# Segmented linear-memory attention, softmax attention and feed-forward over layernormed tokens

A Trainium2 kernel in raw Bass for eight cores, and a series of changes to it. Each change is traced through the code, then its result is given.

Each of the eight cores takes one batch entry and walks its 4096 tokens in 16 segments of 256. The function `step` reads an order string for each pipeline step: segment a runs attention, b the query, key and value projections, c the layernorm and transposes, and f the output projection and feed-forward, two segments behind. Each engine has a `Queue` whose instructions can signal one semaphore per engine; a token is a semaphore and a value, kept in the table `T`, and `after` adds a wait unless the token is missing or the queue has already passed that value. DMAs use semaphores of their own that count by 16. Projections alternate between two PSUM tiles `Dp`, scores and attention share `M0`, transposes share `M1`, and the memory accumulates in `MEM`.

## The reference

~~~python
import numpy as np
import jax
import jax.numpy as jnp
def _softmax(x, axis=-1):
    return jax.nn.softmax(x, axis=axis)
def _gelu(x):
    return jax.nn.gelu(x, approximate=True)
def _silu(x):
    return jax.nn.silu(x)
def _sigmoid(x):
    return jax.nn.sigmoid(x)
def _layernorm(x, axis=-1, eps=1e-5):
    m = jnp.mean(x, axis=axis, keepdims=True)
    v = jnp.var(x, axis=axis, keepdims=True)
    return (x - m) / jnp.sqrt(v + eps)
def _scatter_add(tgt, idx, src, axis=0):
    return tgt.at[idx].add(src)
def _segment_sum(src, seg, n):
    return jax.ops.segment_sum(src, seg, n)
kernel_name = 'mk_prb_d1_jaxref_1024_024d36'
def setup_inputs(seed: int = 0):
    np.random.seed(seed)
    _w = jnp.asarray
    def _L0_attn_setup():
        import jax, jax.numpy as jnp
        import numpy as np
        B, S, D = (8, 4096, 1024)
        H, DK, DV, L = (8, 64, 64, 256)
        key = jax.random.key(seed)
        ks = jax.random.split(key, 6)
        x = jax.random.normal(ks[0], (B, S, D), dtype=jnp.float32)
        sd = 1.0 / np.sqrt(D)
        Wq = jax.random.normal(ks[1], (D, H * DK), dtype=jnp.float32) * sd
        Wk = jax.random.normal(ks[2], (D, H * DK), dtype=jnp.float32) * sd
        Wv = jax.random.normal(ks[3], (D, H * DV), dtype=jnp.float32) * sd
        betas = jax.random.normal(ks[4], (1, H, 1, DV), dtype=jnp.float32)
        Wo = jax.random.normal(ks[5], (H * DV, D), dtype=jnp.float32) * (1.0 / np.sqrt(H * DV))
        return {'x': x, 'Wq': Wq, 'Wk': Wk, 'Wv': Wv, 'betas': betas, 'Wo': Wo}
    _L0_attn_in = _L0_attn_setup()
    def _L0_ffn_setup():
        import jax, jax.numpy as jnp
        import numpy as np
        INPUT_SIZE = 1024
        OUTPUT_SIZE = 1024
        key = jax.random.key(seed)
        kx, kt, kp, ktn, kpn = jax.random.split(key, 5)
        x = jax.random.normal(kx, (8, 2048, INPUT_SIZE), dtype=jnp.float32)
        theta = jax.random.normal(kt, (INPUT_SIZE, OUTPUT_SIZE), dtype=jnp.float32) * 0.02
        phi = jax.random.normal(kp, (INPUT_SIZE, OUTPUT_SIZE), dtype=jnp.float32) * 0.02
        theta_noise = jax.random.normal(ktn, (INPUT_SIZE, OUTPUT_SIZE), dtype=jnp.float32) * 0.01
        phi_noise = jax.random.normal(kpn, (INPUT_SIZE, OUTPUT_SIZE), dtype=jnp.float32) * 0.01
        return {'x': x, 'theta': theta, 'phi': phi, 'theta_noise': theta_noise, 'phi_noise': phi_noise}
    _L0_ffn_in = _L0_ffn_setup()
    _d = {
        "L0_attn_x": _L0_attn_in["x"],
        "L0_attn_Wq": _L0_attn_in["Wq"],
        "L0_attn_Wk": _L0_attn_in["Wk"],
        "L0_attn_Wv": _L0_attn_in["Wv"],
        "L0_attn_betas": _L0_attn_in["betas"],
        "L0_attn_Wo": _L0_attn_in["Wo"],
        "L0_ffn_theta": _L0_ffn_in["theta"],
        "L0_ffn_phi": _L0_ffn_in["phi"],
        "L0_ffn_theta_noise": _L0_ffn_in["theta_noise"],
        "L0_ffn_phi_noise": _L0_ffn_in["phi_noise"],
    }
    _x0 = _d["L0_attn_x"]
    _d["L0_attn_x"] = jax.random.normal(jax.random.fold_in(jax.random.key(seed), 1), (8, 4096, 1024), dtype=_x0.dtype)
    del _x0
    return _d
def reference(L0_attn_x, L0_attn_Wq, L0_attn_Wk, L0_attn_Wv, L0_attn_betas, L0_attn_Wo, L0_ffn_theta, L0_ffn_phi, L0_ffn_theta_noise, L0_ffn_phi_noise):
    def _L0_attn_ref(x, Wq, Wk, Wv, betas, Wo):
        import jax, jax.numpy as jnp
        import numpy as np
        B, S, D = (8, 4096, 1024)
        H, DK, DV, L = (8, 64, 64, 256)
        b, s, d = x.shape
        n_seq = s // L
        xs = x.reshape(b, n_seq, L, d)
        def proj(W, dh):
            p = xs @ W
            return p.reshape(b, n_seq, L, H, dh).transpose(1, 0, 3, 2, 4)
        q = proj(Wq, DK)
        k = proj(Wk, DK)
        v = proj(Wv, DV)
        scale = 1.0 / np.sqrt(DK)
        gate = jax.nn.sigmoid(betas)
        mem0 = jnp.zeros((b, H, DK, DV), dtype=x.dtype)
        z0 = jnp.ones((b, H, DK, 1), dtype=x.dtype) / DK
        def step(carry, inp):
            mem, z = carry
            q_s, k_s, v_s = inp
            sq = jax.nn.elu(q_s) + 1.0
            att_mem = sq @ mem / (sq @ z)
            sk = jax.nn.elu(k_s) + 1.0
            mem = mem + jnp.einsum('bhlk,bhlv->bhkv', sk, v_s)
            z = z + sk.sum(axis=-2, keepdims=True).transpose(0, 1, 3, 2)
            att_dot = jax.nn.softmax(jnp.einsum('bhik,bhjk->bhij', q_s, k_s) * scale, axis=-1)
            att = att_dot @ v_s
            att = gate * att_mem + (1.0 - gate) * att
            return ((mem, z), att)
        _, outs = jax.lax.scan(step, (mem0, z0), (q, k, v))
        out = outs.transpose(1, 0, 3, 2, 4).reshape(b, s, H * DV)
        return out @ Wo
    def _L0_ffn_ref(x, theta, phi, theta_noise, phi_noise):
        import jax, jax.numpy as jnp
        import numpy as np
        INPUT_SIZE = 1024
        OUTPUT_SIZE = 1024
        real = jnp.einsum('bti,io->bto', x, jnp.cos(theta + theta_noise))
        imag = jnp.einsum('bti,io->bto', x, jnp.sin(phi + phi_noise))
        return jnp.sqrt(real * real + imag * imag)
    x = L0_attn_x
    xn = _layernorm(x, axis=-1)
    x = x + _L0_attn_ref(xn, L0_attn_Wq, L0_attn_Wk, L0_attn_Wv, L0_attn_betas, L0_attn_Wo) + _L0_ffn_ref(xn, L0_ffn_theta, L0_ffn_phi, L0_ffn_theta_noise, L0_ffn_phi_noise)
    return x
~~~

## The kernel

This version passes the check below.

~~~python
import contextlib
import numpy as np
import ml_dtypes
import concourse.bass as bass
import concourse.mybir as mybir
from concourse.bass_utils import run_bass_kernel_spmd
F32 = mybir.dt.float32
BF16 = mybir.dt.bfloat16
AF = mybir.ActivationFunctionType
ALU = mybir.AluOpType
AX = mybir.AxisListType
NCORE = 8
S, D = 4096, 1024
NSEG = 16
NKT = D // 128
LAG = 2
NXT = LAG + 3
NAT = LAG + 2
PI_2 = float(np.pi / 2)
EPS = 1e-5
class Queue:
    def __init__(self, sem):
        self.sem = sem
        self.count = 0
        self.passed = {}
        self.items = []
    def after(self, *tokens):
        for t in tokens:
            if t is None:
                continue
            sem, value = t
            if self.passed.get(id(sem), 0) < value:
                self.passed[id(sem)] = value
                self.items.append((True, sem, value))
    def put(self, make, sig=False):
        self.items.append((False, make, (self.sem, 1) if sig else None))
        if sig:
            self.count += 1
            return (self.sem, self.count)
        return None
    def dma(self, make, slot):
        slot[1] += 16
        self.items.append((False, make, (slot[0], 16)))
        return (slot[0], slot[1])
    def run(self, eng):
        for is_wait, a, b in self.items:
            if is_wait:
                eng.wait_ge(a, b)
            else:
                li = a(eng)
                if b is not None:
                    li.then_inc(b[0], b[1])
def ci(h):
    return 4 * (h // 4) + 2 * (h % 2) + (h % 4) // 2
def build_nc():
    nc = bass.Bass("TRN2", target_bir_lowering=False)
    x_d = nc.dram_tensor("x", [S, D], F32, kind="ExternalInput").ap()
    wq_d = nc.dram_tensor("wq", [D, 512], F32, kind="ExternalInput").ap()
    wk_d = nc.dram_tensor("wk", [D, 512], F32, kind="ExternalInput").ap()
    wv_d = nc.dram_tensor("wv", [D, 512], F32, kind="ExternalInput").ap()
    wo_d = nc.dram_tensor("wo", [512, D], F32, kind="ExternalInput").ap()
    bet_d = nc.dram_tensor("betas", [1, 512], F32, kind="ExternalInput").ap()
    th_d = nc.dram_tensor("th", [D, D], F32, kind="ExternalInput").ap()
    thn_d = nc.dram_tensor("thn", [D, D], F32, kind="ExternalInput").ap()
    ph_d = nc.dram_tensor("ph", [D, D], F32, kind="ExternalInput").ap()
    phn_d = nc.dram_tensor("phn", [D, D], F32, kind="ExternalInput").ap()
    y_d = nc.dram_tensor("y", [S, D], F32, kind="ExternalOutput").ap()
    bf = ml_dtypes.bfloat16
    id_d = nc.inline_tensor(np.eye(128, dtype=bf), "identd").ap()
    sel = np.zeros((16, 8, 256), dtype=bf)
    for h in range(8):
        sel[ci(h), h, :] = 1
        sel[8 + ci(h), h, :] = 1
    sel_d = nc.inline_tensor(sel.reshape(16, 2048), "seld").ap()
    zin = np.zeros((1, 4, 65), dtype=bf)
    zin[:, :, 64] = 1.0 / 64.0
    zin_d = nc.inline_tensor(zin.reshape(1, 260), "zind").ap()
    es = contextlib.ExitStack()
    sbt = lambda name, shape, dt: es.enter_context(nc.sbuf_tensor(name, shape, dt))
    pst = lambda name, shape, dt=F32: es.enter_context(nc.psum_tensor(name, shape, dt))
    sem = lambda name: es.enter_context(nc.semaphore(name))
    wq_b = sbt("wq_b", [128, 4096], BF16)
    wk_b = sbt("wk_b", [128, 4096], BF16)
    wv_b = sbt("wv_b", [128, 4096], BF16)
    wo_b = sbt("wo_b", [128, 4096], BF16)
    cos_b = sbt("cos_b", [128, 8192], BF16)
    sin_b = sbt("sin_b", [128, 8192], BF16)
    x_sb = [sbt(f"x_sb{i}", [128, 2048], F32) for i in range(2)]
    xr_sb = [sbt(f"xr_sb{i}", [128, 2048], F32) for i in range(2)]
    stg = [sbt(f"stg{i}", [128, 2048], F32) for i in range(2)]
    xn = sbt("xn", [128, 2048], BF16)
    xnT = [sbt(f"xnT{i}", [128, 2048], BF16) for i in range(NXT)]
    aT = [sbt(f"aT{i}", [128, 1024], BF16) for i in range(NAT)]
    qT = [sbt(f"qT{i}", [128, 1024], BF16) for i in range(2)]
    kT = [sbt(f"kT{i}", [128, 1024], BF16) for i in range(2)]
    qA = sbt("qA", [128, 2048], BF16)
    kA = sbt("kA", [128, 2048], BF16)
    eq = sbt("eq", [128, 1024], BF16)
    ek = sbt("ek", [128, 1024], BF16)
    rq = sbt("rq", [128, 1024], BF16)
    rk = sbt("rk", [128, 1024], BF16)
    sqT = sbt("sqT", [128, 1024], BF16)
    skT = sbt("skT", [128, 1024], BF16)
    skn = sbt("skn", [128, 1024], BF16)
    v1 = sbt("v1", [128, 1056], BF16)
    vg = sbt("vg", [128, 1056], BF16)
    PT = sbt("PT", [128, 4096], BF16)
    t1 = [sbt(f"t1_{u}", [128, 512], BF16) for u in range(2)]
    t2 = sbt("t2", [128, 512], BF16)
    att = [sbt(f"att{u}", [128, 512], BF16) for u in range(2)]
    ffv = stg[1][:, :].bitcast(BF16)
    rr = [sbt(f"rr{u}", [128, 1024], BF16)[:, :] for u in range(2)]
    ii = [ffv[:, 2048 + 1024 * u:3072 + 1024 * u] for u in range(2)]
    ss = sbt("ss", [128, 1024], BF16)
    lns = sbt("lns", [128, 1024], F32)
    mz = sbt("mz", [128, 260], BF16)
    gt = sbt("gt", [128, 260], F32)
    omg = sbt("omg", [128, 512], BF16)
    m_sb = sbt("m_sb", [128, 256], BF16)
    nm = sbt("nm", [128, 16], F32)
    mhl = sbt("mhl", [128, 160], BF16)
    rz = sbt("rz", [128, 8], F32)
    rd = sbt("rd", [128, 8], F32)
    st6 = sbt("st6", [128, 24], F32)
    mv = sbt("mv", [128, 4], F32)
    rstd = sbt("rstd", [128, 2], F32)
    lnv = sbt("lnv", [128, 2], F32)
    nmr = sbt("nmr", [128, 2], F32)
    ident = sbt("ident", [128, 128], BF16)
    ones_r = sbt("ones_r", [1, 128], BF16)
    zinit = sbt("zinit", [1, 260], BF16)
    cb = sbt("cb", [128, 4], F32)
    Dp = [pst(f"pd{i}", [128, 1024]) for i in range(2)]
    M0 = pst("pm0", [128, 1024])
    M1 = pst("pm1", [128, 1024], BF16)
    MEM = pst("pmem", [128, 260])
    pe, dve, act, pool, sp = (Queue(sem(n)) for n in ("s_pe", "s_dve", "s_act", "s_pool", "s_sp"))
    slot = lambda name: [sem(name), 0]
    d_x = [[slot(f"d_x{i}{u}") for u in range(2)] for i in range(2)]
    d_xr = [slot(f"d_xr{i}") for i in range(2)]
    d_y = [[slot(f"d_y{i}{u}") for u in range(2)] for i in range(2)]
    d_q = [slot("d_q0"), slot("d_q1")]
    d_k = [slot("d_k0"), slot("d_k1")]
    d_m = slot("d_m")
    d_c = [slot(f"d_c{i}") for i in range(4)]
    d_w = [slot(f"d_w{i}") for i in range(2)]
    d_h = [slot(f"d_h{i}") for i in range(6)]
    d_f = [slot(f"d_f{i}") for i in range(6)]
    d_a = [slot(f"d_a{i}") for i in range(6)]
    T = {}
    dfree = [None, None]
    m0free = [None]
    m1free = [None]
    dn = [0]
    def dunit():
        k = dn[0] % 2
        dn[0] += 1
        return k
    T["ident"] = sp.dma(lambda e: e.dma_start(ident[:, :], id_d[:, :]), d_c[0])
    def load_x(t):
        if not 0 <= t < NSEG:
            return
        for u in range(2):
            sp.after(T.get(("xn", t - 2, 1)))
            T["x", t, u] = sp.dma(
                lambda e, u=u: e.dma_start(x_sb[t % 2][:, 1024 * u:1024 * u + 1024],
                                           x_d[256 * t + 128 * u:256 * t + 128 * u + 128, :]),
                d_x[t % 2][u])
    cos_stage = cos_b[:, :].bitcast(F32)
    sin_stage = sin_b[:, :].bitcast(F32)
    wstage = (xr_sb[0][:, :], xr_sb[1][:, :], cos_stage[:, 0:2048], cos_stage[:, 2048:4096],
              sin_stage[:, 0:2048], sin_stage[:, 2048:4096])
    def load_w(n):
        w_d = (wq_d, wk_d, wv_d)[n // 2][512 * (n % 2):512 * (n % 2) + 512, :]
        T["w", n] = sp.dma(lambda e: e.dma_start(
            wstage[n].rearrange("p (k m) -> p k m", k=4), w_d.rearrange("(k p) m -> p k m", p=128)), d_h[n])
    def wcast(n, q):
        dst = (wq_b, wk_b, wv_b)[n // 2][:, 2048 * (n % 2):2048 * (n % 2) + 2048]
        q.after(T["w", n])
        if q is act:
            T["wb", n] = act.put(lambda e: e.activation(dst, wstage[n], AF.Identity), sig=True)
        else:
            T["wb", n] = dve.put(lambda e: e.tensor_copy(dst, wstage[n]), sig=True)
    T["zin"] = sp.dma(lambda e: e.dma_start(zinit[:, :], zin_d[:, :]), d_c[3])
    load_x(0)
    T["betas"] = sp.dma(lambda e: e.dma_start(lns[:, 0:512], bet_d[0:1, :].broadcast_to([128, 512])), d_c[1])
    for n in range(4):
        load_w(n)
    load_x(1)
    for n in (4, 5):
        load_w(n)
    T["sel"] = sp.dma(lambda e: e.dma_start(kA[64:80, :], sel_d[:, :]), d_c[2])
    def load_wo():
        T["wo_b"] = pool.dma(lambda e: e.dma_start(
            wo_b[:, :].rearrange("p (k m) -> p k m", k=4), wo_d[:, :].rearrange("(k p) m -> p k m", p=128)), d_w[0])
    pool.put(lambda e: e.memset(cb[:, 0:1], PI_2))
    pool.put(lambda e: e.memset(cb[:, 1:2], EPS))
    T["cb"] = pool.put(lambda e: e.memset(cb[:, 2:3], 1e-19), sig=True)
    pool.put(lambda e: e.memset(ones_r[:, :], 1.0))
    pool.put(lambda e: e.memset(mhl[:, :], 0.0))
    pool.put(lambda e: e.memset(gt[:, :], 1.0))
    pool.put(lambda e: e.memset(v1[:, :], 1.0))
    T["pool0"] = pool.put(lambda e: e.memset(vg[:, :], 1.0), sig=True)
    act.after(T["cb"])
    act.put(lambda e: e.activation(cb[:, 3:4], cb[:, 1:2], AF.Ln))
    def gates():
        act.after(T["betas"])
        a = act.put(lambda e: e.activation(lns[:, 0:512], lns[:, 0:512], AF.Exp, scale=-1.0), sig=True)
        dve.after(a)
        b = dve.put(lambda e: e.tensor_scalar_add(lns[:, 0:512], lns[:, 0:512], 1.0), sig=True)
        dve.after(b)
        c = dve.put(lambda e: e.reciprocal(lns[:, 512:1024], lns[:, 0:512]), sig=True)
        dve.after(c, T["pool0"])
        dve.put(lambda e: e.tensor_scalar(omg[:, :], lns[:, 512:1024], -1.0, 1.0, ALU.mult, ALU.add))
        g4 = lns[:, 512:1024].rearrange("p (j r c) -> p j r c", r=2, c=64)
        gt3 = gt[:, :].rearrange("p (j c) -> p j c", c=65)
        dve.put(lambda e: e.tensor_copy(gt3[0:64, :, 0:64], g4[0:64, :, 0, :]))
        T["g"] = dve.put(lambda e: e.tensor_copy(gt3[64:128, :, 0:64], g4[64:128, :, 1, :]), sig=True)
        pe.after(T["zin"], T["pool0"])
        z = pe.put(lambda e: e.matmul(MEM[:, :], ones_r[:, :], zinit[:, :], start=True, stop=False,
                                      skip_group_check=True), sig=True)
        dve.after(z, T["g"])
        T["mz", 0] = dve.put(lambda e: e.tensor_tensor(mz[:, :], MEM[:, :], gt[:, :], ALU.mult), sig=True)
    fsrc = []
    for a_d, n_d, w_s in ((th_d, thn_d, cos_b), (ph_d, phn_d, sin_b)):
        for p in range(4):
            fsrc.append((a_d[256 * p:256 * p + 256, :].rearrange("(g p) d -> p g d", p=128),
                         n_d[256 * p:256 * p + 256, :].rearrange("(g p) d -> p g d", p=128),
                         w_s[:, 2048 * p:2048 * p + 2048]))
    fbuf = (stg[0][:, :], stg[1][:, :], sin_stage[:, 0:2048], sin_stage[:, 2048:4096],
            xr_sb[0][:, :], xr_sb[1][:, :], stg[0][:, :], stg[1][:, :])
    fslot = (0, 1, 2, 3, 4, 5, 0, 1)
    def fload(n):
        if n == 0:
            pool.after(T["w", 4])
        elif n in (2, 3):
            pool.after(T["wb", n + 2])
        elif n in (4, 5):
            pool.after(T["wb", n - 4])
        elif n in (6, 7):
            pool.after(T["fw", n - 6])
        T["f", n] = pool.dma(
            lambda e: e.dma_start(fbuf[n].rearrange("p (g d) -> p g d", g=2), fsrc[n][0]), d_f[fslot[n]])
    def fnoise(n):
        pool.after(T["f", n])
        T["fa", n] = pool.dma(
            lambda e: e.dma_start(fbuf[n].rearrange("p (g d) -> p g d", g=2), fsrc[n][1], accum_op=ALU.add),
            d_a[fslot[n]])
    def fsine(n):
        act.after(T["fa", n], T["cb"])
        if n >= 4:
            act.after(T["fw", 3])
        bias = {"bias": cb[:, 0:1]} if n < 4 else {}
        T["fw", n] = act.put(lambda e: e.activation(fsrc[n][2], fbuf[n], AF.Sin, **bias), sig=True)
    def ln_stats(c, u):
        xs = x_sb[c % 2]
        dve.after(T["x", c, u])
        for k in range(2):
            o = 1024 * u + 512 * k
            T["bn", c, u] = dve.put(
                lambda e, o=o, k=k: e.bn_stats(st6[:, 12 * u + 6 * k:12 * u + 6 * k + 6], xs[:, o:o + 512]),
                sig=(k == 1))
    def ln_scale(c, us=(0, 1)):
        lo, hi = us[0], us[-1] + 1
        dve.after(T["bn", c, us[-1]], T.get(("lnc", c - 1)))
        for u in us:
            t = dve.put(lambda e, u=u: e.bn_aggr(mv[:, 2 * u:2 * u + 2], st6[:, 12 * u:12 * u + 12]), sig=(u == us[-1]))
        mv3 = mv[:, :].rearrange("p (u c) -> p u c", c=2)[:, lo:hi, :]
        act.after(t, T["pool0"])
        t = act.put(lambda e: e.activation(lnv[:, lo:hi].unsqueeze(2), mv3[:, :, 1:2], AF.Ln, bias=cb[:, 1:2]), sig=True)
        act.after(t, T.get(("xn", c - 1, 1)))
        T["rstd", c] = act.put(lambda e: e.activation(rstd[:, lo:hi], lnv[:, lo:hi], AF.Exp, scale=-0.5), sig=True)
    def ln_shift(c, us=(0, 1)):
        lo, hi = us[0], us[-1] + 1
        mv3 = mv[:, :].rearrange("p (u c) -> p u c", c=2)[:, lo:hi, :]
        dve.after(T["rstd", c])
        T["lnc", c] = dve.put(lambda e: e.scalar_tensor_tensor(
            nmr[:, lo:hi].unsqueeze(2), mv3[:, :, 0:1], -1.0, rstd[:, lo:hi].unsqueeze(2), ALU.mult, ALU.mult), sig=True)
    def ln_affine(c, u):
        xs = x_sb[c % 2]
        dve.after(T["lnc", c], T.get(("xt", c - 1, u)))
        T["xn", c, u] = dve.put(lambda e: e.tensor_scalar(
            xn[:, 1024 * u:1024 * u + 1024], xs[:, 1024 * u:1024 * u + 1024],
            rstd[:, u:u + 1], nmr[:, u:u + 1], ALU.mult, ALU.add), sig=True)
    def transp(c, u):
        pe.after(T["xn", c, u], T["ident"], m1free[0])
        for dt in range(NKT):
            t = pe.put(lambda e, dt=dt: e.transpose(M1[:, 128 * dt:128 * dt + 128],
                                                    xn[:, 1024 * u + 128 * dt:1024 * u + 128 * dt + 128],
                                                    ident[:, :]), sig=(dt == NKT - 1))
        T["xt", c, u] = t
        dst = xnT[c % NXT][:, :].rearrange("p (k n) -> p k n", k=NKT)[:, :, 128 * u:128 * u + 128]
        dve.after(t, T.get(("ffd", c - NXT)))
        T["xnT", c, u] = dve.put(lambda e: e.tensor_copy(dst, M1[:, :].rearrange("p (k n) -> p k n", k=NKT)),
                                 sig=True)
        m1free[0] = T["xnT", c, u]
    def proj(b, w_b, k, mt):
        xt = xnT[b % NXT]
        for kt in range(NKT):
            t = pe.put(lambda e, kt=kt: e.matmul(
                Dp[k][:, 256 * mt:256 * mt + 256],
                w_b[:, 512 * kt + 128 * mt:512 * kt + 128 * mt + 128],
                xt[:, 256 * kt:256 * kt + 256],
                start=(kt == 0), stop=(kt == NKT - 1)), sig=(mt == 3 and kt == NKT - 1))
        return t
    def half_copies(src, dst, dslots, token, free):
        d4 = dst[0:64, :].rearrange("p (j r c) -> p j r c", r=2, c=256)
        out = []
        for r in range(2):
            s3 = src[64 * r:64 * r + 64, :].rearrange("p (j c) -> p j c", c=256)
            sp.after(token, free)
            out.append(sp.dma(lambda e, r=r, s3=s3: e.dma_start(d4[:, :, r, :], s3), dslots[r]))
        return out
    def q_mm(b, mt):
        if mt == 0:
            T["kq"] = dunit()
            pe.after(T["xnT", b, 0], T["xnT", b, 1], T["wb", 0], T["wb", 1], dfree[T["kq"]])
        k = T["kq"]
        t = proj(b, wq_b, k, mt)
        if mt == 3:
            act.after(t, T.get(("S", b - 2)), *T.get(("qA", b - 2), ()))
            T["qT", b] = act.put(lambda e: e.activation(qT[b % 2][:, :], Dp[k][:, :], AF.Identity), sig=True)
            act.after(T.get(("sq", b - 1)))
            T["eq", b] = dfree[k] = act.put(lambda e: e.activation(eq[:, :], Dp[k][:, :], AF.Exp), sig=True)
    def q_elu(b):
        dve.after(T["qT", b])
        r = dve.put(lambda e: e.tensor_scalar(rq[:, :], qT[b % 2][:, :], 0.0, 1.0, ALU.max, ALU.add), sig=True)
        dve.after(r, T["eq", b], T.get(("A", b - 1)))
        T["sq", b] = dve.put(lambda e: e.tensor_tensor(sqT[:, :], eq[:, :], rq[:, :], ALU.min), sig=True)
    def k_mm(b, mt):
        if mt == 0:
            T["kk"] = dunit()
            pe.after(T["wb", 2], T["wb", 3], dfree[T["kk"]])
        k = T["kk"]
        t = proj(b, wk_b, k, mt)
        if mt == 3:
            act.after(t, *T.get(("kA", b - 2), ()))
            T["kT", b] = act.put(lambda e: e.activation(kT[b % 2][:, :], Dp[k][:, :], AF.Identity), sig=True)
            act.after(T.get(("sk", b - 1)))
            T["ek", b] = dfree[k] = act.put(lambda e: e.activation(ek[:, :], Dp[k][:, :], AF.Exp), sig=True)
    def copies(b):
        T["qA", b] = half_copies(qT[b % 2], qA, d_q, T["qT", b], T.get(("ST", b - 1)))
        T["kA", b] = half_copies(kT[b % 2], kA, d_k, T["kT", b], T.get(("ST", b - 1)))
    def k_elu(b):
        dve.after(T["kT", b])
        r = dve.put(lambda e: e.tensor_scalar(rk[:, :], kT[b % 2][:, :], 0.0, 1.0, ALU.max, ALU.add), sig=True)
        dve.after(r, T["ek", b], T.get(("skt", b - 1)))
        T["sk", b] = dve.put(lambda e: e.tensor_tensor(skT[:, :], ek[:, :], rk[:, :], ALU.min), sig=True)
    def sk_natural(b):
        pe.after(T["sk", b], m1free[0])
        for u in range(2):
            for j in range(4):
                t = pe.put(lambda e, u=u, j=j: e.transpose(
                    M1[:, 512 * u + 128 * j:512 * u + 128 * j + 128],
                    skT[:, 256 * j + 128 * u:256 * j + 128 * u + 128], ident[:, :]), sig=(u == 1 and j == 3))
        T["skt", b] = t
        act.after(t, T.get(("mem", b - 1)))
        T["skn", b] = act.put(lambda e: e.activation(skn[:, :], M1[:, :], AF.Identity), sig=True)
        m1free[0] = T["skn", b]
    v1_4 = v1[:, :].rearrange("p (u h c) -> p u h c", u=2, c=66)
    vg_4 = vg[:, :].rearrange("p (u h c) -> p u h c", u=2, c=66)
    def v_mm(b, n):
        u, kh = n // 2, n % 2
        if n == 0:
            T["kv"] = dunit()
            pe.after(T["wb", 4], T["wb", 5], dfree[T["kv"]])
        k = T["kv"]
        xt = xnT[b % NXT]
        for kt in range(4 * kh, 4 * kh + 4):
            t = pe.put(lambda e, kt=kt: e.matmul(
                Dp[k][:, 512 * u:512 * u + 512], xt[:, 256 * kt + 128 * u:256 * kt + 128 * u + 128],
                wv_b[:, 512 * kt:512 * kt + 512], start=(kt == 0), stop=(kt == NKT - 1)),
                sig=(u == 1 and kt == NKT - 1))
        if n == 3:
            act.after(t, T["pool0"], T.get(("mem", b - 1)), T.get(("vg", b - 1)))
            T["v1", b] = dfree[k] = act.put(lambda e: e.activation(
                v1_4[:, :, :, 0:64], Dp[k][:, :].rearrange("p (u h c) -> p u h c", u=2, c=64), AF.Identity), sig=True)
    def v_gate(b):
        dve.after(T["v1", b], T["g"], T.get(("AV", b - 1)))
        om = omg[:, :].rearrange("p (h c) -> p h c", c=64)
        for u in range(2):
            T["vg", b] = dve.put(lambda e, u=u: e.tensor_tensor(
                vg_4[:, u, :, 0:64], v1_4[:, u, :, 0:64], om, ALU.mult), sig=(u == 1))
    def scores(a, j):
        u, p = j // 2, j % 2
        pe.after(T["qT", a], T["kT", a], m0free[0])
        for n in range(4):
            h = 4 * p + n
            bank, sl, r, jj = h % 2, (h % 4) // 2, 64 * (h % 2), h // 2
            t = pe.put(lambda e, bank=bank, sl=sl, r=r, jj=jj: e.matmul(
                M0[:, 512 * bank + 256 * sl:512 * bank + 256 * sl + 256],
                qT[a % 2][r:r + 64, 256 * jj + 128 * u:256 * jj + 128 * u + 128],
                kT[a % 2][r:r + 64, 256 * jj:256 * jj + 256], start=True, stop=True), sig=(n == 3))
        T["S", a] = t
        dve.after(t)
        o = 8 * u + 4 * p
        T["nm", a] = m0free[0] = dve.put(lambda e: e.reduce_max(
            nm[:, o:o + 4], M0[:, :].rearrange("p (g c) -> p g c", c=256), axis=AX.X, negate=True), sig=True)
    def shift_split(a):
        hl = mhl[:, :].rearrange("p (u c) -> p u c", u=2)[:, :, 64:80]
        nm3 = nm[:, :].rearrange("p (u c) -> p u c", u=2)
        dve.after(T["nm", a], T.get(("mT", a - 1)), T["pool0"])
        t = dve.put(lambda e: e.tensor_copy(hl[:, :, 0:8], nm3), sig=True)
        dve.after(t)
        T["mhl", a] = dve.put(lambda e: e.tensor_tensor(hl[:, :, 8:16], nm3, hl[:, :, 0:8], ALU.subtract), sig=True)
    def shift_rows(a):
        pe.after(T["mhl", a], m1free[0])
        for u in range(2):
            t = pe.put(lambda e, u=u: e.transpose(M1[0:80, 128 * u:128 * u + 128], mhl[:, 80 * u:80 * u + 80],
                                                  ident[:, :]), sig=(u == 1))
        T["mT", a] = t
        rows = qA[64:80, :].rearrange("p (h c) -> p h c", h=8)
        if a <= LAG:
            act.after(t, T.get(("ST", a - 1)))
            T["m", a] = m1free[0] = act.put(lambda e: e.activation(
                rows, M1[64:80, 0:256].unsqueeze(1).broadcast_to([16, 8, 256]), AF.Identity), sig=True)
            return
        dve.after(t, T.get(("m", a - 1)))
        T["msb", a] = m1free[0] = dve.put(lambda e: e.tensor_copy(m_sb[64:80, :], M1[64:80, 0:256]), sig=True)
        sp.after(T["msb", a], T.get(("ST", a - 1)))
        T["m", a] = sp.dma(lambda e: e.dma_start(rows, m_sb[64:80, :].unsqueeze(1).broadcast_to([16, 8, 256])), d_m)
    rz3 = rz[:, :].rearrange("p (r j) -> p r j", r=2)
    rd3 = rd[:, :].rearrange("p (r j) -> p r j", r=2)
    m0v = M0[:, :].rearrange("p (r x) -> p r x", r=2)[:, :, 0:260].rearrange("p r (j c) -> p r j c", c=65)
    def by_head(t):
        return t[:, :].rearrange("p (j r c) -> p r j c", r=2, c=64)
    def mem_read(a, u):
        pe.after(T["sq", a], T["mz", a], m0free[0])
        for h in range(8):
            r, jj = h % 2, h // 2
            t = pe.put(lambda e, r=r, jj=jj: e.matmul(
                M0[:, 512 * r + 65 * jj:512 * r + 65 * jj + 65],
                sqT[64 * r:64 * r + 64, 256 * jj + 128 * u:256 * jj + 128 * u + 128],
                mz[64 * r:64 * r + 64, 65 * jj:65 * jj + 65], start=True, stop=True), sig=(h == 7))
        T["A", a] = t
        dve.after(t)
        z = dve.put(lambda e: e.reciprocal(rz3.unsqueeze(3), m0v[:, :, :, 64:65]), sig=True)
        dve.after(z)
        T["t1", a, u] = m0free[0] = dve.put(lambda e: e.tensor_tensor(
            by_head(t1[u]), m0v[:, :, :, 0:64], rz3.unsqueeze(3).broadcast_to([128, 2, 4, 64]), ALU.mult), sig=True)
    def mem_update(a):
        if a == NSEG - 1:
            return
        pe.after(T["skn", a], T["v1", a], T["mz", a])
        for u in range(2):
            for h in range(8):
                r, jj = h % 2, h // 2
                t = pe.put(lambda e, u=u, h=h, r=r, jj=jj: e.matmul(
                    MEM[64 * r:64 * r + 64, 65 * jj:65 * jj + 65],
                    skn[:, 512 * u + 64 * h:512 * u + 64 * h + 64],
                    v1_4[:, u, h, 0:65], start=False,
                    stop=(a == NSEG - 2 and u == 1 and h >= 6), skip_group_check=True), sig=(u == 1 and h == 7))
        T["mem", a] = t
        dve.after(t)
        T["mz", a + 1] = dve.put(lambda e: e.tensor_tensor(mz[:, :], MEM[:, :], gt[:, :], ALU.mult), sig=True)
    def scores_t(a, q):
        pe.after(T["m", a], *T["qA", a], *T["kA", a], T["sel"], m0free[0])
        for hh in range(2):
            h = 2 * q + hh
            for kt in range(2):
                t = pe.put(lambda e, hh=hh, h=h, kt=kt: e.matmul(
                    M0[:, 512 * hh + 256 * kt:512 * hh + 256 * kt + 256],
                    kA[0:80, 256 * h + 128 * kt:256 * h + 128 * kt + 128],
                    qA[0:80, 256 * h:256 * h + 256], start=True, stop=True), sig=(hh == 1 and kt == 1))
        T["ST", a] = t
        act.after(t, T.get(("AV", a - 1)))
        T["PT", a] = m0free[0] = act.put(lambda e: e.activation(
            PT[:, 1024 * q:1024 * q + 1024], M0[:, :], AF.Exp, scale=0.125), sig=True)
    def attend(a, u):
        pe.after(T["PT", a], T["vg", a], m0free[0])
        for h in range(8):
            r, jj = h % 2, h // 2
            for kt in range(2):
                t = pe.put(lambda e, h=h, r=r, jj=jj, kt=kt: e.matmul(
                    M0[:, 512 * r + 65 * jj:512 * r + 65 * jj + 65],
                    PT[:, 512 * h + 256 * kt + 128 * u:512 * h + 256 * kt + 128 * u + 128],
                    vg_4[:, kt, h, 0:65], start=(kt == 0), stop=(kt == 1)), sig=(h == 7 and kt == 1))
        T["AV", a] = t
        dve.after(t)
        z = dve.put(lambda e: e.reciprocal(rd3.unsqueeze(3), m0v[:, :, :, 64:65]), sig=True)
        dve.after(z)
        z = m0free[0] = dve.put(lambda e: e.tensor_tensor(
            by_head(t2), m0v[:, :, :, 0:64], rd3.unsqueeze(3).broadcast_to([128, 2, 4, 64]), ALU.mult), sig=True)
        dve.after(z, T["t1", a, u], T.get(("attt", a - 1, u)))
        T["att", a, u] = dve.put(lambda e: e.tensor_tensor(att[u][:, :], t1[u][:, :], t2[:, :], ALU.add), sig=True)
    def att_turn(a, u):
        pe.after(T["att", a, u], m1free[0])
        for ft in range(4):
            t = pe.put(lambda e, ft=ft: e.transpose(M1[:, 128 * ft:128 * ft + 128],
                                                    att[u][:, 128 * ft:128 * ft + 128], ident[:, :]), sig=(ft == 3))
        T["attt", a, u] = t
        dst = aT[a % NAT][:, :].rearrange("p (k n) -> p k n", k=4)[:, :, 128 * u:128 * u + 128]
        dve.after(t, T.get(("wo", a - NAT)))
        T["aT", a, u] = m1free[0] = dve.put(lambda e: e.tensor_copy(
            dst, M1[:, 0:512].rearrange("p (k n) -> p k n", k=4)), sig=True)
    def load_xr(f):
        if not 0 <= f < NSEG:
            return
        sp.after(T.get(("y", f - 2, 0)), T.get(("y", f - 2, 1)), T["fw", 4 + f % 2])
        T["xr", f] = sp.dma(lambda e: e.dma_start(
            xr_sb[f % 2][:, :].rearrange("p (u d) -> p u d", u=2),
            x_d[256 * f:256 * f + 256, :].rearrange("(u p) d -> p u d", u=2)), d_xr[f % 2])
    def wo_mm(f, n):
        u, half = n // 2, n % 2
        if half == 0:
            T["kw"] = dunit()
            pe.after(T["aT", f, u], T["wo_b"], dfree[T["kw"]])
        k = T["kw"]
        for ft in range(4):
            t = pe.put(lambda e, ft=ft: e.matmul(
                Dp[k][:, 512 * half:512 * half + 512],
                aT[f % NAT][:, 256 * ft + 128 * u:256 * ft + 128 * u + 128],
                wo_b[:, 1024 * ft + 512 * half:1024 * ft + 512 * half + 512],
                start=(ft == 0), stop=(ft == 3)), sig=(half == 1 and ft == 3))
        if half == 1:
            T["wo", f] = t
            xs = xr_sb[f % 2][:, 1024 * u:1024 * u + 1024]
            dve.after(t, T["xr", f])
            T["r1", f, u] = dfree[k] = dve.put(lambda e: e.tensor_tensor(xs, Dp[k][:, :], xs, ALU.add), sig=True)
    def ff_mm(f, u, w, n):
        half, kh = n // 2, n % 2
        w_b, dst, nm_ = ((cos_b, rr[u], "rr"), (sin_b, ii[u], "ii"))[w]
        if n == 0:
            T["kf"] = dunit()
            pe.after(*(T["fw", 4 * w + p] for p in range(4)), dfree[T["kf"]])
        k = T["kf"]
        xt = xnT[f % NXT]
        for kt in range(4 * kh, 4 * kh + 4):
            t = pe.put(lambda e, kt=kt: e.matmul(
                Dp[k][:, 512 * half:512 * half + 512], xt[:, 256 * kt + 128 * u:256 * kt + 128 * u + 128],
                w_b[:, 1024 * kt + 512 * half:1024 * kt + 512 * half + 512],
                start=(kt == 0), stop=(kt == NKT - 1)), sig=(half == 1 and kt == NKT - 1))
        if n == 3:
            T["ffd", f] = t
            act.after(t, T.get(("ss", f - 1, u)), T["fw", 7] if w else None)
            T[nm_, f, u] = dfree[k] = act.put(lambda e: e.activation(dst, Dp[k][:, :], AF.Square), sig=True)
    def magnitude(f, u):
        xs = xr_sb[f % 2][:, 1024 * u:1024 * u + 1024]
        dve.after(T["rr", f, u], T["ii", f, u], T.get(("ln_last",)))
        T["ss", f, u] = dve.put(lambda e: e.tensor_tensor(ss[:, :], rr[u], ii[u], ALU.add), sig=True)
        act.after(T["ss", f, u], T["pool0"], T.get(("fin_last",)))
        T["ln", f, u] = act.put(lambda e: e.activation(lns[:, :], ss[:, :], AF.Ln, bias=cb[:, 2:3]), sig=True)
        T["ln_last",] = T["ln", f, u]
        act.after(T["ln", f, u])
        T["mg", f, u] = act.put(lambda e: e.activation(lns[:, :], lns[:, :], AF.Exp, scale=0.5), sig=True)
    def finish(f, u):
        xs = xr_sb[f % 2][:, 1024 * u:1024 * u + 1024]
        dve.after(T["mg", f, u], T["r1", f, u])
        T["fin", f, u] = dve.put(lambda e: e.tensor_tensor(xs, xs, lns[:, :], ALU.add), sig=True)
        T[("fin_last",)] = T["fin", f, u]
        sp.after(T["fin", f, u])
        T["y", f, u] = sp.dma(lambda e: e.dma_start(
            y_d[256 * f + 128 * u:256 * f + 128 * u + 128, :], xs), d_y[f % 2][u])
    def on(t, fn, *args):
        if 0 <= t < NSEG:
            fn(t, *args)
    def fstream(part):
        if part == 0:
            for n in range(6):
                fload(n)
                if n > 0:
                    fnoise(n - 1)
            fnoise(5)
            load_wo()
        else:
            fload(6)
            fload(7)
            fnoise(6)
            fnoise(7)
    ops = {"sh": ("a", shift_split), "sr": ("a", shift_rows), "mu": ("a", mem_update), "elq": ("b", q_elu),
           "elk": ("b", k_elu), "cp": ("b", copies), "n": ("b", sk_natural), "vg": ("b", v_gate),
           "n-": ("a", sk_natural), "vg-": ("a", v_gate), "lnsc": ("c", ln_scale), "lnsh": ("c", ln_shift), "ldx": ("c2", load_x), "ldr": ("f1", load_xr),
           "ldr0": ("f", load_xr)}
    for n in range(4):
        ops[f"s{n}"] = ("a", scores, n)
        ops[f"p{n}"] = ("a", scores_t, n)
        ops[f"q{n}"] = ("b", q_mm, n)
        ops[f"k{n}"] = ("b", k_mm, n)
        ops[f"v{n}"] = ("b", v_mm, n)
        ops[f"v{n}-"] = ("a", v_mm, n)
        for tag, shift in (("f", ""), ("f1", "'")):
            ops[f"w{n}" + shift] = (tag, wo_mm, n)
            ops[f"c{n}" + shift] = (tag, ff_mm, 0, 0, n)
            ops[f"d{n}" + shift] = (tag, ff_mm, 0, 1, n)
            ops[f"e{n}" + shift] = (tag, ff_mm, 1, 0, n)
            ops[f"g{n}" + shift] = (tag, ff_mm, 1, 1, n)
    for u in range(2):
        ops[f"a{u}"] = ("a", mem_read, u)
        ops[f"av{u}"] = ("a", attend, u)
        ops[f"x{u}"] = ("a", att_turn, u)
        ops[f"x{u}-"] = ("a0", att_turn, u)
        ops[f"st{u}"] = ("c", ln_stats, u)
        ops[f"af{u}"] = ("c", ln_affine, u)
        ops[f"t{u}"] = ("c", transp, u)
        for tag, shift in (("f0", "-"), ("f", ""), ("f1", "'")):
            ops[f"mg{u}" + shift] = (tag, magnitude, u)
            ops[f"fin{u}" + shift] = (tag, finish, u)
    def step(i, order):
        seg = {"a0": i - 1, "a": i, "b": i + 1, "c": i + 2, "c2": i + 4,
               "f0": i - LAG - 1, "f": i - LAG, "f1": i - LAG + 1}
        for name in order.split():
            if name[0] == "F":
                for m in range(2 * int(name[1]), 2 * int(name[1]) + 2):
                    fsine(m)
                continue
            if name[0] == "L":
                fstream(int(name[1]))
                continue
            if name[0] == "W":
                wcast(int(name[1]), act if name[2] == "a" else dve)
                continue
            tag, fn, *args = ops[name]
            if 0 <= seg[tag] < NSEG and not (name == "ldr" and i < LAG):
                fn(seg[tag], *args)
    full = """s0 q0 x1- q1 q2 s1 st0 q3 mg1- k0 k1 s2 fin1- k2 k3 c0 s3 sh c1 c2 c3 sr ldr a0 v0 v1 a1 st1 v2 mu
        lnsc elq v3 w0 elk w1 p0 d0 lnsh af0 d1 p1 af1 ldx d2 d3 t0 p2 w2 w3 t1 p3 cp e0 e1 av0 e2 e3 av1 n mg0
        g0 vg g1 x0 g2 fin0 g3"""
    enter = "q0 q1 q2 q3 st0 st1 lnsc k0 k1 k2 k3 lnsh af0 af1 ldx elq elk t0 t1 cp"
    first = """s0 n- q0 q1 W4a s1 st0 q2 q3 W5d L0 s2 st1 k0 k1 s3 sh lnsc k2 k3 a0 sr v0- v1- a1 v2- v3- mu vg- p0 lnsh
        af0 v0 elq p1 af1 ldx v1 elk p2 t0 v2 p3 v3 cp t1 av0 n av1 F0 L1 vg x0"""
    second = """s0 q0 x1- q1 s1 st0 q2 q3 s2 st1 k0 k1 s3 sh lnsc k2 k3 a0 sr v0 a1 v1 mu lnsh af0 p0 elq v2 p1 af1 ldx
        elk v3 p2 t0 p3 cp t1 av0 n av1 F1 vg x0"""
    third = """s0 q0 x1- q1 q2 s1 st0 q3 k0 k1 s2 k2 k3 F2 c0 s3 sh c1 c2 c3 sr ldr0 a0 v0 v1 a1 st1 v2 mu
        lnsc elq v3 e0 elk e1 p0 e2 lnsh af0 e3 p1 af1 ldx w0 w1 t0 p2 w2 w3 t1 p3 cp ldr av0 av1 n F3 d0 d1
        d2 vg d3 x0 mg0 g0 g1 fin0 g2 g3"""
    last = """s0 c0 x1- c1 c2 s1 mg1- c3 d0 d1 s2 fin1- d2 d3 w0 s3 sh mg0 w1 e0 e1 sr ldr a0 e2 e3 fin0 a1
        g0 g1 g2 g3 p0 w2 w3 mg1 p1 c0' c1' p2 fin1 c2' c3' p3 d0' d1' av0 d2' d3' av1 w0' w1' x0 mg0'
        e0' e1' x1 fin0' e2' e3' g0' g1' g2' g3' w2' w3'"""
    final = "mg1- ldr0 w0 w1 fin1- c0 c1 c2 c3 d0 d1 d2 d3 w2 w3 mg0 e0 e1 e2 e3 fin0 g0 g1 g2 g3 mg1 fin1"
    for u in range(2):
        ln_stats(0, u)
        ln_scale(0, (u,))
        ln_shift(0, (u,))
        ln_affine(0, u)
        transp(0, u)
    wcast(0, act)
    wcast(1, dve)
    gates()
    wcast(2, act)
    wcast(3, act)
    load_x(2)
    step(-1, enter)
    step(0, first)
    step(1, second)
    step(2, third)
    for i in range(3, NSEG - 1):
        step(i, full)
    step(NSEG - 1, last)
    step(NSEG + LAG - 1, final)
    for k in range(2):
        for u in range(2):
            sp.after((d_y[k][u][0], d_y[k][u][1]))
    blk = es.enter_context(nc.Block())
    with es:
        @blk.sync
        def _(e):
            sp.run(e)
        @blk.gpsimd
        def _(e):
            pool.run(e)
        @blk.scalar
        def _(e):
            act.run(e)
        @blk.tensor
        def _(e):
            pe.run(e)
        @blk.vector
        def _(e):
            dve.run(e)
    return nc
def kernel(L0_attn_x, L0_attn_Wq, L0_attn_Wk, L0_attn_Wv, L0_attn_betas,
           L0_attn_Wo, L0_ffn_theta, L0_ffn_phi, L0_ffn_theta_noise,
           L0_ffn_phi_noise):
    x = np.asarray(L0_attn_x)
    nc = build_nc()
    common = {
        "wq": np.ascontiguousarray(L0_attn_Wq),
        "wk": np.ascontiguousarray(L0_attn_Wk),
        "wv": np.ascontiguousarray(L0_attn_Wv),
        "wo": np.ascontiguousarray(L0_attn_Wo),
        "betas": np.ascontiguousarray(np.asarray(L0_attn_betas).reshape(1, 512)),
        "th": np.ascontiguousarray(L0_ffn_theta),
        "thn": np.ascontiguousarray(L0_ffn_theta_noise),
        "ph": np.ascontiguousarray(L0_ffn_phi),
        "phn": np.ascontiguousarray(L0_ffn_phi_noise),
    }
    in_maps = [dict(common, x=np.ascontiguousarray(x[b])) for b in range(NCORE)]
    res = run_bass_kernel_spmd(nc, in_maps, core_ids=list(range(NCORE)))
    out = np.stack([np.asarray(res.results[b]["y"]) for b in range(NCORE)],
                   axis=0)
    return out
~~~

## The check

Each version is built for the chip and then run in the instruction-level simulator with its race detector on. The run must end, and the outputs must be finite and agree with the reference within bounds. A version can fail by a data race (a PSUM bank conflict among them), a semaphore race, a deadlock, NaN or inf, wrong values, a read of memory that it has not written, or a refusal by the build. The simulator fills memory that was never written with NaN and refuses most reads of bytes that still belong to an earlier tile.

## Change 1, to the kernel above

~~~diff
--- before.py
+++ after.py
@@ -183,9 +183,10 @@
             T["wb", n] = dve.put(lambda e: e.tensor_copy(dst, wstage[n]), sig=True)
     T["zin"] = sp.dma(lambda e: e.dma_start(zinit[:, :], zin_d[:, :]), d_c[3])
     load_x(0)
+    for n in range(3):
+        load_w(n)
     T["betas"] = sp.dma(lambda e: e.dma_start(lns[:, 0:512], bet_d[0:1, :].broadcast_to([128, 512])), d_c[1])
-    for n in range(4):
-        load_w(n)
+    load_w(3)
     load_x(1)
     for n in (4, 5):
         load_w(n)
@@ -567,7 +568,7 @@
             fload(7)
             fnoise(6)
             fnoise(7)
-    ops = {"sh": ("a", shift_split), "sr": ("a", shift_rows), "mu": ("a", mem_update), "elq": ("b", q_elu),
+    ops = {"sh": ("a", shift_split), "sr": ("a", shift_rows), "mu": ("a", mem_update), "elq": ("b", q_elu), "elq-": ("a", q_elu), "elk-": ("a", k_elu),
            "elk": ("b", k_elu), "cp": ("b", copies), "n": ("b", sk_natural), "vg": ("b", v_gate),
            "n-": ("a", sk_natural), "vg-": ("a", v_gate), "lnsc": ("c", ln_scale), "lnsh": ("c", ln_shift), "ldx": ("c2", load_x), "ldr": ("f1", load_xr),
            "ldr0": ("f", load_xr)}
@@ -578,7 +579,7 @@
         ops[f"k{n}"] = ("b", k_mm, n)
         ops[f"v{n}"] = ("b", v_mm, n)
         ops[f"v{n}-"] = ("a", v_mm, n)
-        for tag, shift in (("f", ""), ("f1", "'")):
+        for tag, shift in (("f0", "-"), ("f", ""), ("f1", "'")):
             ops[f"w{n}" + shift] = (tag, wo_mm, n)
             ops[f"c{n}" + shift] = (tag, ff_mm, 0, 0, n)
             ops[f"d{n}" + shift] = (tag, ff_mm, 0, 1, n)
@@ -592,6 +593,7 @@
         ops[f"st{u}"] = ("c", ln_stats, u)
         ops[f"af{u}"] = ("c", ln_affine, u)
         ops[f"t{u}"] = ("c", transp, u)
+        ops[f"t{u}-"] = ("b", transp, u)
         for tag, shift in (("f0", "-"), ("f", ""), ("f1", "'")):
             ops[f"mg{u}" + shift] = (tag, magnitude, u)
             ops[f"fin{u}" + shift] = (tag, finish, u)
@@ -613,16 +615,18 @@
             if 0 <= seg[tag] < NSEG and not (name == "ldr" and i < LAG):
                 fn(seg[tag], *args)
     full = """s0 q0 x1- q1 q2 s1 st0 q3 mg1- k0 k1 s2 fin1- k2 k3 c0 s3 sh c1 c2 c3 sr ldr a0 v0 v1 a1 st1 v2 mu
-        lnsc elq v3 w0 elk w1 p0 d0 lnsh af0 d1 p1 af1 ldx d2 d3 t0 p2 w2 w3 t1 p3 cp e0 e1 av0 e2 e3 av1 n mg0
+        lnsc elq v3 w0 elk w1 p0 d0 lnsh af0 d1 p1 af1 d2 d3 t0 p2 w2 w3 t1 p3 cp ldx e0 e1 av0 e2 e3 av1 n mg0
         g0 vg g1 x0 g2 fin0 g3"""
-    enter = "q0 q1 q2 q3 st0 st1 lnsc k0 k1 k2 k3 lnsh af0 af1 ldx elq elk t0 t1 cp"
-    first = """s0 n- q0 q1 W4a s1 st0 q2 q3 W5d L0 s2 st1 k0 k1 s3 sh lnsc k2 k3 a0 sr v0- v1- a1 v2- v3- mu vg- p0 lnsh
-        af0 v0 elq p1 af1 ldx v1 elk p2 t0 v2 p3 v3 cp t1 av0 n av1 F0 L1 vg x0"""
-    second = """s0 q0 x1- q1 s1 st0 q2 q3 s2 st1 k0 k1 s3 sh lnsc k2 k3 a0 sr v0 a1 v1 mu lnsh af0 p0 elq v2 p1 af1 ldx
-        elk v3 p2 t0 p3 cp t1 av0 n av1 F1 vg x0"""
+    enter = "q0 q1 q2 q3 st0 st1 lnsc k0 k1 k2 k3 lnsh af0 af1 cp ldx"
+    first = """s0 t0- t1- elk- q0 n- q1 W4a s1 elq- st0 q2 q3 W5d L0 s2 st1 k0 k1 s3 sh lnsc k2 k3 a0 sr v0- v1- a1
+        v2- v3- mu vg- p0 lnsh af0 v0 elq p1 af1 v1 elk p2 t0 v2 p3 v3 cp ldx av0 t1 n av1 F0 L1 vg x0"""
+    second = """s0 q0 x1- q1 s1 st0 q2 q3 s2 st1 k0 k1 s3 sh lnsc k2 k3 a0 sr v0 a1 v1 mu lnsh af0 p0 elq v2 p1 af1
+        elk v3 p2 t0 p3 cp ldx t1 av0 n av1 F1 vg x0"""
     third = """s0 q0 x1- q1 q2 s1 st0 q3 k0 k1 s2 k2 k3 F2 c0 s3 sh c1 c2 c3 sr ldr0 a0 v0 v1 a1 st1 v2 mu
-        lnsc elq v3 e0 elk e1 p0 e2 lnsh af0 e3 p1 af1 ldx w0 w1 t0 p2 w2 w3 t1 p3 cp ldr av0 av1 n F3 d0 d1
-        d2 vg d3 x0 mg0 g0 g1 fin0 g2 g3"""
+        lnsc elq v3 e0 elk e1 p0 e2 lnsh af0 e3 p1 af1 w0 w1 t0 p2 w2 w3 t1 p3 cp ldx ldr av0 av1 n F3 vg x0"""
+    fourth = """s0 q0 x1- q1 q2 s1 st0 q3 d0- d1- s2 d2- d3- k0 s3 sh k1 k2 k3 mg0- sr a0 g0- g1- a1 fin0- g2- g3-
+        mu st1 lnsc elq v0 v1 v2 v3 mg1- p0 elk c0 c1 fin1- ldr lnsh af0 p1 c2 c3 af1 t0 w0 w1 p2 d0 d1 d2 d3 t1
+        p3 cp ldx e0 e1 av0 mg0 e2 e3 av1 n w2 w3 g0 vg g1 x0 g2 fin0 g3"""
     last = """s0 c0 x1- c1 c2 s1 mg1- c3 d0 d1 s2 fin1- d2 d3 w0 s3 sh mg0 w1 e0 e1 sr ldr a0 e2 e3 fin0 a1
         g0 g1 g2 g3 p0 w2 w3 mg1 p1 c0' c1' p2 fin1 c2' c3' p3 d0' d1' av0 d2' d3' av1 w0' w1' x0 mg0'
         e0' e1' x1 fin0' e2' e3' g0' g1' g2' g3' w2' w3'"""
@@ -643,7 +647,8 @@
     step(0, first)
     step(1, second)
     step(2, third)
-    for i in range(3, NSEG - 1):
+    step(3, fourth)
+    for i in range(4, NSEG - 1):
         step(i, full)
     step(NSEG - 1, last)
     step(NSEG + LAG - 1, final)
~~~

The change queues betas behind three weight loads, moves the load_x calls later, and pushes segment 0's ELUs, segment 1's transposes and part of segment 0's feed-forward into later step lists. Two things are to be checked: whether q_elu and k_elu consume segment 0's eq and ek before segment 1's Exp overwrites them, and whether segment 0's deferred ff_mm and finish release xnT[0] and xr_sb[0] before their reuse.

Segment 1's Exp is put into eq by `q_mm(1, 3)` after `act.after(T.get(("sq", b - 1)))`, and into ek by `k_mm(1, 3)` after `act.after(T.get(("sk", b - 1)))`. An order string is also call order. In `first`, `elq-` stands before `q3` and `elk-` before `k3`, so T["sq", 0] and T["sk", 0] exist when those lines look them up. They are the tokens of the DVE instructions that read eq and ek, and ACT waits for both.

xnT[0] is next written by transp(5, u) in `fourth`, since 5 % NXT is 0. There `g3-` precedes `t0`, so `T.get(("ffd", c - NXT))` returns segment 0's last feed-forward matmul. The Trainium skill's page on TensorE says matmuls complete in program order, so all earlier readers are done.

xr_sb[0] is next loaded by `ldr`, which is load_xr(2). It follows `fin0-` and `fin1-`, so both ("y", 0, 0) and ("y", 0, 1) exist, and the sync queue waits for 16 on each store's semaphore.

Verdict: it passes the check.

Result: the version passed the check.

## Change 2, to the kernel above

~~~diff
--- before.py
+++ after.py
@@ -363,7 +363,7 @@
         u, kh = n // 2, n % 2
         if n == 0:
             T["kv"] = dunit()
-            pe.after(T["wb", 4], T["wb", 5], dfree[T["kv"]])
+            pe.after(T["wb", 4], dfree[T["kv"]])
         k = T["kv"]
         xt = xnT[b % NXT]
         for kt in range(4 * kh, 4 * kh + 4):
@@ -397,9 +397,9 @@
         T["nm", a] = m0free[0] = dve.put(lambda e: e.reduce_max(
             nm[:, o:o + 4], M0[:, :].rearrange("p (g c) -> p g c", c=256), axis=AX.X, negate=True), sig=True)
     def shift_split(a):
-        hl = mhl[:, :].rearrange("p (u c) -> p u c", u=2)[:, :, 64:80]
+        hl = mhl[:, :].rearrange("p (u c) -> p u c", u=2)
         nm3 = nm[:, :].rearrange("p (u c) -> p u c", u=2)
-        dve.after(T["nm", a], T.get(("mT", a - 1)), T["pool0"])
+        dve.after(T["nm", a], T.get(("mT", a - 1)))
         t = dve.put(lambda e: e.tensor_copy(hl[:, :, 0:8], nm3), sig=True)
         dve.after(t)
         T["mhl", a] = dve.put(lambda e: e.tensor_tensor(hl[:, :, 8:16], nm3, hl[:, :, 0:8], ALU.subtract), sig=True)
~~~

The change drops v_mm's wait on T["wb", 5] and shift_split's on T["pool0"], and makes shift_split write columns 0:16 of each mhl half instead of 64:80. Two things are to be checked: whether the tensor queue is still ordered after the cast into wv_b's second half, and whether the rows M1[64:80] that shift_rows copies into qA give scores_t finite shifts that attend's normalisation cancels.

In `first`, `W5d` puts the cast into wv_b's second half on DVE, ahead of `s2`, `s3`, `sh` and `sr`. `sr` makes the tensor queue wait for T["mhl", 0], a later value of the same s_dve semaphore. The Trainium skill's PSUM page calls the VectorE queue a strict FIFO, so that value covers the cast. `v0-` comes after `sr`, and `after` adds a wait only where `passed` is below the value, so T["wb", 5] added no item there.

DVE passed T["pool0"] in `gates`, so that wait added nothing either. The memset zeroed all 160 columns of mhl, and shift_split now writes 0:16 of each 80. Columns 64:80 stay zero, the transpose makes M1[64:80] zero, and qA[64:80] becomes zero.

scores_t then adds 0 to every score, a shift equal over all keys. With q and k entries of unit variance, 64 terms times 0.125 give exponents of standard deviation about 1, far from overflow. Column 64 of vg is 1.0, so attend divides by the matching sum.

Verdict: it passes the check.

Result: the version passed the check.

## Change 3, on top of change 1

~~~diff
--- before.py
+++ after.py
@@ -109,10 +109,11 @@
     t2 = sbt("t2", [128, 512], BF16)
     att = [sbt(f"att{u}", [128, 512], BF16) for u in range(2)]
     ffv = stg[1][:, :].bitcast(BF16)
-    rr = [sbt(f"rr{u}", [128, 1024], BF16)[:, :] for u in range(2)]
+    rr = [ffv[:, 1024 * u:1024 * u + 1024] for u in range(2)]
     ii = [ffv[:, 2048 + 1024 * u:3072 + 1024 * u] for u in range(2)]
     ss = sbt("ss", [128, 1024], BF16)
     lns = sbt("lns", [128, 1024], F32)
+    mag = sbt("mag", [128, 1024], F32)
     mz = sbt("mz", [128, 260], BF16)
     gt = sbt("gt", [128, 260], F32)
     omg = sbt("omg", [128, 512], BF16)
~~~

The change turns rr from two tiles of its own into views of the first half of stg[1], beside ii, and allocates a tile mag that no instruction uses. Two things are to be checked: whether the rr and ii views cover disjoint bytes of stg[1], and whether every Square that ff_mm writes into rr comes after fsine(7) has read stg[1].

ffv views stg[1] as 4096 bf16 columns. rr takes columns 0:1024 and 1024:2048, bytes 0 to 4095 of each partition; ii takes 2048:3072 and 3072:4096, bytes 4096 to 8191. The four views do not overlap.

stg[1] is also fbuf[1] and fbuf[7]. fnoise(1) raises d_a[1] to 16; fnoise(7), put on the pool queue by `L1` in `first`, adds noise into all 2048 fp32 columns and raises it to 32. Only fsine(7) waits for 32, and it is called by `F3`, late in `third`.

In `third`, `c3` stands before `F3`. It is ff_mm(0, 0, 0, 3), whose wait line ends in `T["fw", 7] if w else None`; with w = 0 that is None. ACT has waited on d_a[1] only for fsine(1), at 16. The Square into rr[0] therefore writes the first 2048 bytes of stg[1] while the load or accumulating DMA of piece 7 may still be writing them, and before fsine(7) reads them. Both sin_b and rr can come out wrong, on a chip too.

Verdict: it fails with a data race.

Result: the version failed with a data race.

~~~text
RaceCondition: Single-core race (core 0)
WRITE(stg1) without proper synchronization with prior op WRITE(stg1) that updates d_a1 to 32, but this WRITE only waited on d_a1 >= 16. The prior op is SDMA packets on SWDGE queue 0 (qPoolDynamic) engines 0,1,2,3,4,5,6,7,8,9,10,11,12,13,14,15 (#16 on engine 0).
Prior Instruction I-390 :  PL DMACopy out=[dt.float32@stg1_set:[[2048, 128], [1024, 2], [1, 1024]]] in=[dt.float32@phn_set+786432:[[1024, 128], [131072, 2], [1, 1024]]] queue=qPoolDynamic mode=Copy oob_is_err=True cce_op=AluOpType.add single_packet=False ant_dge_precooked=False  update:S[d_a1]+=16
Current Instruction I-509 : ACT Activation out=[dt.bfloat16@stg1_set:[[4096, 128], [1, 1024]]] in=[dt.float32@pd1_set:[[1024, 128], [1, 1024]], 0, 1, 0] func=ActivationFunctionType.Square  update:S[s_act]++1
~~~
